# A change to a kernel

A Trainium2 kernel in raw Bass. Each change is traced through the code before it is run; then its result is given, and at the end why.

## The inputs

From the reference program:

~~~python
kernel_name = 'mk_audio_tower_d4_tok_aud1d256_r4_574c9d'
~~~

The reference program's inputs, by name, type and shape:

~~~text
x: float32 [64, 4000]
L0_attn_Wq: float32 [64, 64]
L0_attn_bq: float32 [64]
L0_attn_Wk: float32 [64, 64]
L0_attn_bk: float32 [64]
L0_attn_Wv: float32 [64, 64]
L0_attn_bv: float32 [64]
L0_attn_Wo: float32 [64, 64]
L0_attn_bo: float32 [64]
L0_ffn_Wr: float32 [64, 8]
L0_ffn_br: float32 [8]
L0_ffn_W1: float32 [8, 64, 128]
L0_ffn_b1: float32 [8, 128]
L0_ffn_W2: float32 [8, 128, 64]
L0_ffn_b2: float32 [8, 64]
L0_ffn_gamma: float32 [64]
L0_ffn_beta: float32 [64]
L1_attn_W_Q: float32 [64, 64]
L1_attn_W_K: float32 [64, 64]
L1_attn_W_V: float32 [64, 64]
L1_ffn_ln1_w: float32 [64]
L1_ffn_ln2_w: float32 [64]
L1_ffn_wq: float32 [64, 64]
L1_ffn_wk: float32 [32, 64]
L1_ffn_wv: float32 [32, 64]
L1_ffn_wo: float32 [64, 64]
L1_ffn_router_w: float32 [8, 64]
L1_ffn_w1: float32 [8, 170, 64]
L1_ffn_w2: float32 [8, 64, 170]
L1_ffn_w3: float32 [8, 170, 64]
L2_attn_W_embed: float32 [3, 192, 64]
L2_attn_b_embed: float32 [3, 192]
L2_attn_W_out: float32 [64, 192]
L2_attn_b_out: float32 [64]
L2_ffn_attention_mask: float32 [8, 1, 1, 1024]
L2_ffn_wr: float32 [64, 1]
L2_ffn_br: float32 [1]
L2_ffn_w1: float32 [64, 256]
L2_ffn_b1: float32 [256]
L2_ffn_w2: float32 [256, 64]
L2_ffn_b2: float32 [64]
L3_attn_Wqkv: float32 [64, 1536]
L3_attn_Wout: float32 [512, 64]
L3_attn_bout: float32 [64]
L3_ffn_gate_w: float32 [64, 8]
L3_ffn_gate_b: float32 [8]
L3_ffn_w1: float32 [8, 64, 256]
L3_ffn_b1: float32 [8, 256]
L3_ffn_w2: float32 [8, 256, 64]
L3_ffn_b2: float32 [8, 64]
~~~

## The kernel

This version passes the check below. Parts that the changes do not touch are left out, as marked.

~~~python
import itertools
import math
from contextlib import ExitStack
import numpy as np
import concourse.bass as bass
from concourse import mybir
F32 = mybir.dt.float32
BF16 = mybir.dt.bfloat16
ALU = mybir.AluOpType
ACT = mybir.ActivationFunctionType
AX = mybir.AxisListType
BATCH, SAMPLES = 64, 4000
C = 64
POINTS = 4 * (SAMPLES - 1) + 1
T = (POINTS - 64) // 64 + 1
PT = 125
OFF = T - PT
ROWS = (OFF, PT)
PAIRS = BATCH // 2
# ... lines 20 to 148 left out
    def one(self):
        self.fired += 1
        return self.sem, self.unit
    def after(self, i, k=None):
        k = self.per - 1 if k is None else k
        return self.sem, (i * self.per + (self.per + k + 2)) * self.unit
    def before(self, i):
        return self.sem, (i * self.per + (self.per + 1)) * self.unit
# ... lines 157 to 166 left out
    def one(self, u):
        self.fired += 1
        return self.sems[u], 16
    def after(self, n, u):
        return self.sems[u], (n - u) * (8 * self.per) + 16 * self.per + self.start
    def lagging(self, n, u):
        return self.sems[u], (n - u) * (8 * self.per) + 16
class Stage:
    def __init__(self, pr, name):
        self.pr, self.nc, self.name, self.events, self.ctx = pr, pr.nc, name, {}, ExitStack()
        self.before, self.used = pr.last.events if pr.last else {}, []
# ... lines 178 to 184 left out
    def __exit__(self, *e):
        if e[0] is None:
            self.ctx.__exit__(None, None, None)
        for s in self.events.values():
            if s.fired != s.per and not (s.fired and s.fired % s.per == 0 and s.loops == s.fired // s.per):
                MISCOUNTED[s.key] = s.fired // s.loops
            self.pr.spare += s.sems if isinstance(s, TransferEvents) else [s.sem]
# ... lines 192 to 201 left out
    def held(self, engine):
        gate = self.pr.gates.get(engine.engine)
        if gate is None:
            gate = self.pr.gates[engine.engine] = self.nc.alloc_semaphore(name=f"held_{len(self.pr.gates)}")
        engine.sem_inc(gate, 1)
    def psum(self, name, shape, dt=F32):
        return self.ctx.enter_context(self.nc.psum_tensor(f"{self.name}_{name}", shape, dt))
    def begin(self, sp):
# ... lines 210 to 213 left out
        for s in self.events.values():
            if isinstance(s, TransferEvents):
# ... lines 216 to 222 left out
def bc(ap, n):
    return bass.AP(ap.tensor, ap.offset, [list(x) for x in ap.ap] + [[0, n]])
def bcm(ap, at, n):
    a = [list(x) for x in ap.ap]
    return bass.AP(ap.tensor, ap.offset, a[:at] + [[0, n]] + a[at:])
def load_pair(sp, tile, dram, i, width=C):
    src = dram[bass.ds(i * 2, 2)]
    return [sp.dma_start(tile[:, t, :, :], bass.AP(src.tensor, src.offset + t * OFF * width,
                                                   [[width, PT], [T * width, 2], [1, width]]))
            for t in range(2)]
def store_pair(sp, dram, tile, i, width=C):
    dst = dram[bass.ds(i * 2, 2)]
    return [sp.dma_start(bass.AP(dst.tensor, dst.offset + t * OFF * width,
                                 [[width, ROWS[t]], [T * width, 2], [1, width]]), tile[0:ROWS[t], t, :, :])
            for t in range(2)]
class Norm:
    def __init__(self, st, rows, groups, bodies=1, name="norm"):
        self.rows, self.g = rows, groups
        self.sum = st.sb(name + "_sum", [rows, groups])
        self.xc = st.sb(name + "_centered", [rows, groups, C])
        self.sq = st.sb(name + "_squares", [rows, groups, C])
        self.var = st.sb(name + "_var", [rows, groups])
        self.rstd = st.sb(name + "_rstd", [rows, groups])
# ... lines 246 to 249 left out
        self.powered = st.event(name + "_powered", bodies=bodies)
    def center(self, v, i, x, chain):
# ... lines 252 to 255 left out
        v.tensor_tensor(self.xc[:, :, :], x, bc(self.sum[:, :], C), ALU.add).then_inc(*self.centered.one())
    def scale(self, v, i, k, x, out, eps, chain):
# ... lines 258 to 262 left out
        v.wait_ge(*self.powered.after(i, k))
        return v.tensor_tensor(out, x, bc(self.rstd[:, :], C), ALU.mult)
# ... lines 265 to 267 left out
    def power(self, p, i, k):
        p.wait_ge(*self.variance.after(i, k))
        p.tensor_tensor(self.rstd[:, :], self.var[:, :], self.expo[:, :], ALU.pow).then_inc(*self.powered.one())
# ... lines 271 to 275 left out
def stage_tokenizer(pr, A, h):
# ... lines 277 to 285 left out
    with Stage(pr, "tok") as st:
# ... lines 287 to 317 left out
        def load(sp, s):
# ... lines 319 to 322 left out
            sp.dma_start(xs[:, k, :, :], bass.AP(src.tensor, src.offset, [[BATCH, TAPS], [32 * BATCH, PG],
# ... lines 324 to 327 left out
        def store(sp, c):
            q = pairs(c)
            sp.wait_ge(*out_ready.after(c))
            for w2 in range(2):
                n = min(q.stop, Q - w2) - q.start
                dst = h[:, 2 * q.start + w2:2 * q.start + w2 + 1, :]
                sp.dma_start(bass.AP(dst.tensor, dst.offset, [[T * C, BATCH], [2 * C, n], [1, C]]),
# ... lines 335 to 377 left out
        def _(a):
# ... lines 379 to 381 left out
            for s in range(SLOTS):
                if s < GROUPS:
# ... lines 384 to 386 left out
                    a.activation(poly[:, u, :], pI[:, u, 0:COLS], ACT.Square, bias=bias[:, 0:1], scale=r5)
# ... lines 388 to 390 left out
                    a.activation(gauss[:, u, :], gauss[:, u, :], ACT.Exp, bias=bias[:, 2:3],
                                 scale=-0.5).then_inc(*kernels_done.one())
# ... lines 393 to 406 left out
                for c in chunk_at(s, 5):
# ... lines 408 to 411 left out
                    a.activation(lg[:, q, :], lg[:, q, :], ACT.Exp, scale=-1.0).then_inc(*gap_exp.one())
# ... lines 413 to 415 left out
        def _(v):
# ... lines 417 to 422 left out
            for s in range(SLOTS):
# ... lines 424 to 456 left out
                for c in chunk_at(s, 6):
# ... lines 458 to 464 left out
                    mirror = bass.AP(lo.tensor, lo.offset + NF - 2,
# ... lines 466 to 475 left out
def pipelined(engine, front, main, steps=None):
    for step in [()] if steps is None else [(s,) for s in range(steps)]:
        front(0, 0, *step)
    with engine.Fori(0, PAIRS // 2 - 1) as j:
        for u in range(2):
            n = j * 2 + u
            main(n, u, lambda *step: front(n + 1, 1 - u, *step))
    main(PAIRS - 2, 0, lambda *step: front(PAIRS - 1, 1, *step))
    main(PAIRS - 1, 1, lambda *step: None)
class HalfNorm:
    def __init__(self, st, bodies, name="norm", rows=PT, groups=4, ways=1, about=True):
        self.sum = st.sb(name + "_sum", [rows, groups])
        self.xc = st.sb(name + "_centered", [rows, groups, C])
# ... lines 489 to 492 left out
        self.rstd = st.sb(name + "_rstd", shape)
# ... lines 494 to 501 left out
        self.powered = st.event(name + "_powered", bodies=bodies)
    def sums(self, v, n, x):
# ... lines 504 to 506 left out
    def center(self, g, n, x):
        g.wait_ge(*self.summed.after(n))
        g.tensor_tensor(self.xc[:, :, :], x, bc(self.sum[:, :], C), ALU.add).then_inc(*self.centered.one())
    def square(self, g, n):
        g.wait_ge(*self.centered.after(n))
        g.tensor_tensor(self.sq[:, :, :], self.xc[:, :, :], self.xc[:, :, :], ALU.mult).then_inc(*self.squared.one())
    def square_scalar(self, a, n):
        a.wait_ge(*self.centered.after(n))
        a.activation(self.sq[:, :, :], self.xc[:, :, :], ACT.Square).then_inc(*self.squared.one())
# ... lines 516 to 528 left out
    def power(self, g, n):
        g.wait_ge(*self.variance.after(n))
        whole = (slice(None),) * (2 if self.ways == 1 else 3)
        g.tensor_tensor(self.rstd[whole], self.var[whole], self.expo[whole], ALU.pow).then_inc(*self.powered.one())
    def scale(self, g, n, out, way=0):
        g.wait_ge(*self.powered.after(n))
        rstd = self.rstd[:, :] if self.ways == 1 else self.rstd[:, way, :]
        return g.tensor_tensor(out, self.xc[:, :, :], bc(rstd, C), ALU.mult)
def waves(engine, parts, steps, period=2):
    depth = len(parts)
    def slot(s, u):
        for step in range(steps):
            for k in reversed(range(depth)):
                n = s - k
                if isinstance(n, int) and not 0 <= n < PAIRS:
                    continue
                parts[k](n, (u - k) % period, step)
    whole = (PAIRS - depth + 1) // period
    for s in range(depth - 1):
        slot(s, s % period)
    with engine.Fori(0, whole) as j:
        for u in range(period):
            slot(j * period + (depth - 1 + u), (depth - 1 + u) % period)
    for s in range(depth - 1 + period * whole, PAIRS + depth - 1):
        slot(s, s % period)
def since(n, first):
    return not isinstance(n, int) or n >= first
def upto(n):
    return min(n, PAIRS - 1) if isinstance(n, int) else n
# ... lines 558 to 589 left out
def row(ap):
    return bass.AP(ap.tensor, ap.offset, [[0, 1]] + [list(x) for x in ap.ap])
def every_row(ap, rows):
    return bass.AP(ap.tensor, ap.offset, [[0, rows]] + [list(x) for x in ap.ap])
# ... lines 594 to 599 left out
        self.earlier = st.sb("rank_earlier", [rows, EXPERTS * EXPERTS])
# ... lines 601 to 616 left out
def stage_attention0(pr, A, h, mean_dram):
    H, D = 4, 16
    DV = D + 1
    ROOM = 128 // H
    STEPS, PERIOD = 8, 4
    WAVES, ROUNDS = 12, 8
    with Stage(pr, "att0") as st:
        norm = HalfNorm(st, bodies=WAVES)
        tail = HalfNorm(st, bodies=WAVES, name="tail")
# ... lines 626 to 649 left out
        mean = st.sb("mean", [2 * C, 2 * PAIRS])
# ... lines 651 to 655 left out
        names = """xn_ready xT_done xT_ready qk_done k_ready v_done v_ready s_done max_ready m_done qm_ready
            st_done exp_ready o_done OT_ready turned den_ready ob_ready back oT_ready y_done biased h_ready mean_done
            mean_ready"""
        (xn_ready, xT_done, xT_ready, qk_done, k_ready, v_done, v_ready, s_done, max_ready, m_done, qm_ready,
         st_done, exp_ready, o_done, OT_ready, turned, den_ready, ob_ready, back, oT_ready, y_done, biased, h_ready,
         mean_done, mean_ready) = (st.event(x, bodies=WAVES) for x in names.split())
        mean_stored = st.event("mean_stored", dma=True)
        def nothing(n, u, step):
            pass
        block, before = pr.block, st.before
# ... lines 666 to 692 left out
        pX = st.psum("pX", [128, 512])
# ... lines 694 to 699 left out
            streamed(sp, ahead, keep, store, 6)
        @block.gpsimd
        def _(g):
            g.wait_ge(*st.begun())
            st.held(g)
# ... lines 705 to 716 stand in the diff
                if step == 3:
                    g.wait_ge(*kept.after(n, u % 2))
# ... lines 719 to 729 stand in the diff
        def _(pe):
            pe.wait_ge(*st.begun())
            st.held(pe)
            pe.wait_ge(*before["squares_ready"].after((T + 9) // 10 - 1))
            pe.wait_ge(*const_loaded.after(0))
            pe.wait_ge(*memset_done.after(0))
            def project(w, n, u, at):
                for b in range(2):
                    r = slice(b * C, (b + 1) * C)
# ... lines 739 to 749 stand in the diff
                                           xn[0:ROWS[t], t, :, :].rearrange("p b c -> p (b c)"),
                                           ident[0:ROWS[t], 0:ROWS[t]])
                    ins.then_inc(*xT_done.one())
                if step == 5:
                    pe.wait_ge(*xT_ready.after(n))
# ... lines 755 to 775 left out
            def front(n, u, step):
# ... lines 777 to 799 left out
                if step == 7:
                    pe.wait_ge(*k_ready.after(upto(n + 1)))
# ... lines 802 to 806 left out
            def main(n, u, step):
                if step == 1:
                    pe.wait_ge(*max_ready.after(n))
                    pe.wait_ge(*k_ready.after(upto(n + 1)))
# ... lines 811 to 813 left out
                if step % 2 == 0 and isinstance(n, int) and n == PAIRS - 1:
                    d = step // 2
                    if d % 2 == 0:
                        pe.wait_ge(*qm_ready.after(n, d // 2))
                    pe.wait_ge(*exp_ready.after(n, d - 1))
                    st.held(pe)
                    for t in range(2):
                        for side in range(2):
# ... lines 822 to 831 stand in the diff
                            for hd in range(H):
                                ins = pe.matmul(pO[32 * hd:32 * hd + 32, b * T:(b + 1) * T],
# ... lines 834 to 840 stand in the diff
                    if since(n, 2):
                        pe.wait_ge(*mean_ready.after(n - 2))
                    st.held(pe)
                    for t in range(2):
                        for b in range(2):
                            g = 2 * t + b
# ... lines 847 to 853 stand in the diff
                        ins = pe.matmul(pX[:, t * OFF:t * OFF + ROWS[t]],
# ... lines 855 to 886 stand in the diff
                    a.wait_ge(*qk_done.after(n))
                    a.activation(qT[:, u % 2, :, :], pQ[:, :, 0:T], ACT.Identity, bias=bqk[:, 0:1])
                    a.activation(kT[:, u, :, :], pQ[:, :, T:2 * T], ACT.Identity, bias=bqk[:, 1:2]).then_inc(
                        *k_ready.one())
            def main(n, u, step):
                if step % 2 == 0:
                    d = step // 2
                    hd = 2 * (1 - d % 2)
                    a.wait_ge(*st_done.after(n, d))
                    for side in range(2):
                        ins = a.activation(E[:, u % 2, d // 2, :, hd + side, :],
                                           pS[:, side, 0:2 * T].rearrange("p (t n) -> p t n", t=2), ACT.Exp,
# ... lines 899 to 917 stand in the diff
            st.held(v)
            v.memset(M[:, :, :, :, :], 0.0)
            v.memset(V[:, :, :, :, :], 0.0)
            v.memset(tail.expo[:, :], -0.5)
            v.memset(norm.expo[:, :], -0.5)
            v.wait_ge(*const_loaded.after(0))
            v.tensor_copy(ident16[:, :], ident[:, :]).then_inc(*memset_done.one())
            v.wait_ge(*memset_done.after(0))
            def add_max(n, u, b):
# ... lines 927 to 939 stand in the diff
            def front(n, u, step):
                if step == 7:
                    v.wait_ge(*v_done.after(n))
                    v.tensor_tensor(V[:, u % 2, :, :, 0:DV],
                                    pQ[0:PT, :, T:T + 2 * H * DV].rearrange("p t (h d) -> p t h d", d=DV),
# ... lines 945 to 954 left out
                            "p (t n) -> p t n", t=2), AX.X, ALU.max, negate=True)
                    ins.then_inc(*max_ready.one())
                if step == 3:
                    add_max(n, u, 0)
            def main(n, u, step):
# ... lines 960 to 966 stand in the diff
                    v.wait_ge(*den_ready.after(n))
                    v.wait_ge(*back.before(n))
# ... lines 969 to 985 stand in the diff
        @block.sync
        def _(sp):
            closed(sp, store, stored)
            sp.wait_ge(*mean_ready.after(PAIRS - 1))
            for b in range(2):
                dst = mean_dram[:, b:b + 1]
                sp.dma_start(bass.AP(dst.tensor, dst.offset, [[BATCH, C], [2, PAIRS]]),
                             mean[b * C:(b + 1) * C, :].rearrange("c (n k) -> c n k", k=2)[:, :, b],
                             allow_slow_non_contiguous=True).then_inc(*mean_stored.one())
            sp.wait_ge(*mean_stored.after(0))
def stage_router0(pr, A, mean_dram, extra, gates, chosen):
    capacity = float(math.ceil(BATCH * T * 1.25 / EXPERTS))
    E, B, F = EXPERTS, BATCH, 128
    with Stage(pr, "route") as st:
        mT = st.sb("mean", [C + 1, B])
# ... lines 1001 to 1032 left out
        block, before = pr.block, st.before
# ... lines 1034 to 1052 left out
        def _(pe):
# ... lines 1054 to 1056 left out
            pe.wait_ge(*before["mean_ready"].after(PAIRS - 1))
# ... lines 1058 to 1138 left out
def stage_ffn0(pr, A, h, extra, gates, chosen):
    E, F = EXPERTS, 128
    STEPS, PERIOD, WAVES = 4, 8, 16
    with Stage(pr, "ffn0") as st:
        norm = HalfNorm(st, bodies=WAVES)
# ... lines 1144 to 1173 left out
        def nothing(n, u, step):
            pass
        block, before = pr.block, st.before
# ... lines 1177 to 1184 left out
        def weights_of(sp, n, u):
# ... lines 1186 to 1190 left out
            for b in range(2):
                e = sp.value_load(chosen[0:1, bass.ds(n * 2 + b, 1)], min_val=0, max_val=E * E - 1)
                sp.dma_start(W[:, u, b, :], A["ffn0_pairs"][bass.ds(e, 1)].rearrange(
# ... lines 1194 to 1199 left out
        def slot(sp, i, v):
            if not isinstance(i, int) or i + 2 < PAIRS:
                ahead(sp, i + 2, (v + 2) % PERIOD)
            if not isinstance(i, int) or i < PAIRS:
# ... lines 1204 to 1215 left out
        pX = st.psum("pX", [128, 512])
# ... lines 1217 to 1230 left out
        def _(g):
# ... lines 1232 to 1235 left out
            def pre(n, u, step):
# ... lines 1237 to 1239 left out
            def proj(n, u, step):
                if step == 0:
                    norm.power(g, n)
                if step == 1:
# ... lines 1244 to 1246 left out
                    norm.scale(g, n, g4(xn[:, u % 4, :, :, :])).then_inc(*xn_ready.one())
            def main(n, u, step):
                if step == 0:
# ... lines 1250 to 1253 left out
                    g.tensor_tensor(w2[:, u % 2, :, :, :],
                                    W[:, u % 2, :, 2 * F:2 * F + 2 * C].rearrange("p b (k c) -> p b k c", k=2),
                                    bc(gates[:, bass.ds(n, 1), :, :].rearrange("p o b k -> p (o b) k"), C),
                                    ALU.mult).then_inc(*w2_ready.one())
            def ends(n, u, step):
                if step == 1:
                    g.wait_ge(*t_summed.after(n))
                    if since(n, 2):
                        g.wait_ge(*rstd_in.after(n - 2))
                    g.tensor_tensor(txc[:, u % 2, :, :], acc[:, :, :], bc(tsum[:, :], C), ALU.add).then_inc(
                        *t_centered.one())
# ... lines 1265 to 1268 left out
            waves(g, (pre, proj, main, nothing, ends, last), STEPS, PERIOD)
        @block.tensor
        def _(pe):
# ... lines 1272 to 1307 left out
            def post(n, u, step):
# ... lines 1309 to 1315 left out
            waves(pe, (nothing, proj, main, post, nothing, nothing), STEPS, PERIOD)
        @block.scalar
        def _(a):
            a.wait_ge(*st.begun())
            st.held(a)
            def pre(n, u, step):
                if step == 2:
                    norm.square_scalar(a, n)
            def proj(n, u, step):
                if step == 3:
                    a.wait_ge(*xT_done.after(n))
                    a.wait_ge(*hid_done.before(n))
                    a.activation(xT[:, :], pX[:, 0:T], ACT.Copy).then_inc(*xT_ready.one())
# ... lines 1329 to 1338 left out
            def post(n, u, step):
# ... lines 1340 to 1344 left out
            def ends(n, u, step):
                if step == 2:
                    a.wait_ge(*t_centered.after(n))
                    a.wait_ge(*t_added.before(n))
                    a.activation(tsq[:, :, :], txc[:, u % 2, :, :], ACT.Square).then_inc(*t_squared.one())
            waves(a, (pre, proj, main, post, ends, nothing), STEPS, PERIOD)
        @block.vector
        def _(v):
# ... lines 1353 to 1357 left out
            def pre(n, u, step):
                if step == 0:
                    v.wait_ge(*loaded.after(n, u % 2))
                    norm.sums(v, n, g4(Fi[:, u, :, :, :]))
                if step == 3:
                    norm.spread(v, n, 1e-5)
            def proj(n, u, step):
                if step == 2:
                    if since(n, 2):
                        v.wait_ge(*yT_ready.after(n - 2))
                    v.tensor_copy(own[:, u % 2, :], extra[:, bass.ds(n, 1), :].rearrange(
                        "p o k -> p (o k)")).then_inc(*own_ready.one())
            def post(n, u, step):
# ... lines 1371 to 1380 left out
            def ends(n, u, step):
                if step == 2:
                    v.wait_ge(*t_squared.after(n))
                    v.wait_ge(*t_powered.before(n))
                    v.reduce_sum(tvar[:, :], tsq[:, :, :], AX.X).then_inc(*t_added.one())
                    v.wait_ge(*t_added.after(n))
                    v.tensor_scalar(tvar[:, :], tvar[:, :], 1.0 / C, 1e-5, ALU.mult, ALU.add).then_inc(
                        *t_variance.one())
# ... lines 1389 to 1406 left out
            waves(v, (pre, proj, nothing, post, ends, last), STEPS, PERIOD)
# ... lines 1408 to 1415 left out
def stage_retention1(pr, A, h):
    STEPS, WAVES, ROUNDS = 4, 6, 8
    with Stage(pr, "ret1") as st:
        norm = HalfNorm(st, bodies=WAVES)
# ... lines 1420 to 1440 left out
        def nothing(n, u, step):
            pass
        block, before = pr.block, st.before
# ... lines 1444 to 1471 left out
        pX = st.psum("pX", [128, 512])
# ... lines 1473 to 1480 left out
        def _(g):
# ... lines 1482 to 1484 left out
            def even(n, u, step):
# ... lines 1486 to 1488 left out
                if step == 3:
                    norm.power(g, n)
            def turn_in(n, u, step):
                if step == 0:
                    g.wait_ge(*xT_done.before(n))
                    norm.scale(g, n, g4(xn[:, :, :, :])).then_inc(*xn_ready.one())
# ... lines 1495 to 1501 left out
            waves(g, (nothing, even, turn_in, proj, nothing), STEPS)
        @block.tensor
        def _(pe):
# ... lines 1505 to 1557 left out
            waves(pe, (nothing, nothing, turn_in, proj, main), STEPS)
        @block.scalar
        def _(a):
# ... lines 1561 to 1565 left out
            def turn_in(n, u, step):
                if step == 3:
                    a.wait_ge(*xT_done.after(n))
                    a.wait_ge(*v_done.before(n))
                    a.activation(xT[:, :], pX[:, 0:T], ACT.Copy).then_inc(*xT_ready.one())
            def proj(n, u, step):
                if step == 1:
# ... lines 1573 to 1575 left out
                    a.activation(V[:, u, :, :, :].rearrange("p t b c -> p (t b c)"), pV[:, 0:4 * C],
                                 ACT.Copy).then_inc(*v_ready.one())
            waves(a, (nothing, even, turn_in, proj, nothing), STEPS)
        @block.vector
        def _(v):
# ... lines 1581 to 1585 left out
            def pre(n, u, step):
# ... lines 1587 to 1618 left out
def stage_attention1(pr, A, h, hx_dram, flatT_dram, mix_dram):
    H, D, KV = 4, 16, 2
# ... lines 1621 to 1623 left out
    STEPS, PERIOD, WAVES = 8, 4, 12
    with Stage(pr, "att1") as st:
        norm = HalfNorm(st, bodies=WAVES, ways=2)
        tail = HalfNorm(st, bodies=WAVES, name="tail", about=False)
# ... lines 1628 to 1682 left out
        def nothing(n, u, step):
            pass
        block, before = pr.block, st.before
# ... lines 1686 to 1730 left out
        pX = st.psum("pX", [128, 512])
# ... lines 1732 to 1754 left out
        def _(g):
# ... lines 1756 to 1759 left out
            def pre(n, u, step):
# ... lines 1761 to 1763 left out
                if step == 5:
                    norm.power(g, n)
                    g.wait_ge(*xT_done.before(n))
                    norm.scale(g, n, g4(xg[:, :, :, :]), 1).then_inc(*xg_ready.one())
            def proj(n, u, step):
                if step == 0:
                    if since(n, PERIOD):
                        g.wait_ge(*x2_ready.after(n - PERIOD))
                    norm.scale(g, n, g4(x[:, u, :, :, :]), 0).then_inc(*x_ready.one())
# ... lines 1773 to 1780 left out
            def ends(n, u, step):
                if step == 1:
                    g.wait_ge(*x2_ready.after(n))
                    g.wait_ge(*kept.after(n, u % 2))
                    g.wait_ge(*stored.lagging(n, u % 2))
                    st.held(g)
                    g.tensor_tensor(g4(H1[:, u % 2, :, :, :]), g4(X[:, u % 2, :, :, :]), x2[:, :, :],
                                    ALU.add).then_inc(*h_ready.one())
                if step == 2:
                    tail.power(g, n)
                    g.wait_ge(*flT_done.before(n))
                    g.wait_ge(*tail.powered.after(n))
                    g.tensor_tensor(fl[:, :, :], x2[:, :, :], bc(tail.rstd[:, :], C), ALU.mult).then_inc(
                        *fl_ready.one())
# ... lines 1795 to 1803 left out
        def _(pe):
# ... lines 1805 to 1821 left out
            def pre(n, u, step):
                if step == 7:
                    pe.wait_ge(*xg_ready.after(n))
                    pe.wait_ge(*xT_ready.before(n))
                    if since(n, 4):
                        pe.wait_ge(*OT_ready.after(n - 4))
# ... lines 1828 to 1871 left out
            def front(n, u, step):
# ... lines 1873 to 1898 left out
                if step == 7:
                    pe.wait_ge(*max_ready.after(n, 1))
                    pe.wait_ge(*rot_ready.after(upto(n + 1), 1))
# ... lines 1902 to 1904 left out
            def main(n, u, step):
                if step == 1:
                    pe.wait_ge(*max_ready.after(n))
                    pe.wait_ge(*rot_ready.after(upto(n + 1), 1))
# ... lines 1909 to 1921 left out
            def post(n, u, step):
                if step == 1:
                    pe.wait_ge(*exp_ready.after(n))
                    pe.wait_ge(*OT_ready.before(n))
                    pe.wait_ge(*xT_ready.after(upto(n + 3)))
# ... lines 1927 to 1941 left out
                if step == 3:
                    pe.wait_ge(*OT_ready.after(n))
# ... lines 1944 to 1965 left out
            def ends(n, u, step):
                if step == 5:
                    pe.wait_ge(*fl_ready.after(n))
                    pe.wait_ge(*flT_ready.before(n))
                    pe.wait_ge(*OT_ready.after(upto(n + 1)))
                    pe.wait_ge(*xT_ready.after(upto(n + 4)))
                    if since(n, 2):
                        pe.wait_ge(*mixT_ready.after(n - 2))
                    st.held(pe)
                    turned_rows(pO, fl[:, :, :].rearrange("p (t b) c -> p t (b c)", t=2)).then_inc(*flT_done.one())
            def last(n, u, step):
                if step == 1:
                    pe.wait_ge(*flT_ready.after(n))
                    pe.wait_ge(*l_shifted.before(n))
                    pe.wait_ge(*x2_ready.after(upto(n + 1)))
# ... lines 1981 to 1985 left out
            def mixed(n, u, step):
                if step == 3:
                    pe.wait_ge(*mix_ready.after(n))
                    pe.wait_ge(*mixT_ready.before(n))
                    pe.wait_ge(*OT_ready.after(upto(n + 3)))
                    pe.wait_ge(*xT_ready.after(upto(n + 6)))
                    pe.wait_ge(*flT_ready.after(upto(n + 1)))
# ... lines 1993 to 1997 left out
        def _(a):
# ... lines 1999 to 2001 left out
            def pre(n, u, step):
                if step == 3:
                    norm.square_scalar(a, n)
                if step == 7:
                    a.wait_ge(*xT_done.after(n))
                    a.activation(xT[:, u % 2, :], pO[:, 0:T], ACT.Copy, scale=ln[:, 0:1]).then_inc(*xT_ready.one())
            def front(n, u, step):
                if step == 0:
                    a.wait_ge(*v_done.after(n))
                    a.activation(V[:, u, :, :, 0:D].rearrange("p t g d -> p (t g) d"),
                                 pQ[0:PT, 0, 0:4 * KV * D].rearrange("p (g d) -> p g d", d=D),
                                 ACT.Copy).then_inc(*v_ready.one())
            def main(n, u, step):
                if step % 2 == 0:
# ... lines 2016 to 2018 left out
                    a.activation(EX[:, u % 2, d // 2, hd:hd + 2, :], pS[:, 0:2, 0:LOW], ACT.Exp,
                                 scale=D ** -0.5).then_inc(*exp_ready.one())
            def post(n, u, step):
                if step == 1:
                    a.wait_ge(*o_done.after(n))
                    a.activation(OT[:, :, :].rearrange("p b t -> p (b t)"), pO[:, 0:2 * T], ACT.Copy).then_inc(
                        *OT_ready.one())
                if step == 5:
                    a.wait_ge(*back.after(n))
                    a.activation(oT[:, :], pX[:, 0:T], ACT.Copy).then_inc(*oT_ready.one())
            def ends(n, u, step):
                if step == 0:
                    a.wait_ge(*x2_ready.after(n))
                    a.activation(tail.sq[:, :, :], x2[:, :, :], ACT.Square).then_inc(*tail.squared.one())
                if step == 5:
                    a.wait_ge(*flT_done.after(n))
                    a.wait_ge(*handed_on.lagging(n, u % 2))
                    st.held(a)
                    a.activation(flT[:, u % 2, :], pO[:, 0:T], ACT.Copy, scale=ln[:, 1:2]).then_inc(
                        *flT_ready.one())
# ... lines 2039 to 2042 left out
            def mixed(n, u, step):
                if step == 3:
# ... lines 2045 to 2047 left out
                    a.activation(mixT[:, u % 2, :], pO[0:2 * E, 0:T], ACT.Copy).then_inc(*mixT_ready.one())
            waves(a, (pre, nothing, front, main, post, ends, last, mixed), STEPS, PERIOD)
        @block.vector
        def _(v):
# ... lines 2052 to 2078 left out
            def pre(n, u, step):
# ... lines 2080 to 2091 left out
            def front(n, u, step):
# ... lines 2093 to 2106 left out
            def post(n, u, step):
# ... lines 2108 to 2121 left out
            def ends(n, u, step):
                if step == 1:
                    tail.spread(v, n, 1e-6)
# ... lines 2125 to 2182 left out
        self.st = st
# ... lines 2184 to 2208 left out
def stage_experts1(pr, A, h, hx_dram, flatT_dram, mix_dram):
    E, NCH = EXPERTS, 12
    with Stage(pr, "moe1") as st:
# ... lines 2212 to 2234 left out
        h_ready = st.event("h_ready", bodies=BODIES)
        block, before = pr.block, st.before
# ... lines 2237 to 2288 left out
        def _(g):
            g.wait_ge(*st.begun())
            st.held(g)
            def front(n, u):
# ... lines 2293 to 2301 left out
        def _(pe):
# ... lines 2303 to 2307 left out
            def front(n, u, k):
# ... lines 2309 to 2357 left out
        def _(a):
            a.wait_ge(*st.begun())
            st.held(a)
            def front(n, u, k):
                a.wait_ge(*gate_done.after(n, k))
                a.activation(sl[:, k % 3, :, :], pH[:, k % 3, :, 0:T], ACT.Silu).then_inc(*silu_ready.one())
            def main(n, u, ahead):
                for step in range(NCH):
                    ahead(step)
                    if step == 6:
                        a.wait_ge(*y_done.after(n))
                        a.activation(yT[:, :], pY[:, 0:T], ACT.Copy).then_inc(*yT_ready.one())
            pipelined(a, front, main, steps=NCH)
        @block.vector
        def _(v):
            v.wait_ge(*st.begun())
            st.held(v)
            def front(n, u, k):
# ... lines 2376 to 2396 left out
def stage_attention2(pr, A, h):
# ... lines 2398 to 2400 left out
    STEPS, PERIOD, WAVES, ROUNDS = 5, 6, 14, 8
    GR = 2 * HEADS
    EVEN = TH // 16 * 16
    with Stage(pr, "att2") as st:
        norm = HalfNorm(st, bodies=WAVES, rows=TH, groups=GR)
# ... lines 2406 to 2438 left out
        def nothing(n, u, step):
# ... lines 2440 to 2445 left out
        block, before = pr.block, st.before
# ... lines 2447 to 2470 left out
        pX = st.psum("pX", [128, 512])
# ... lines 2472 to 2488 left out
        def _(g):
# ... lines 2490 to 2502 left out
            def turn_in(n, u, step):
                if step == 2:
# ... lines 2505 to 2508 left out
                    norm.scale(g, n, g4(xn[:, u % 2, :, :, :])).then_inc(*xn_ready.one())
# ... lines 2510 to 2517 left out
        def _(pe):
# ... lines 2519 to 2580 left out
            def ends(n, u, step):
                if step == 1:
                    pe.wait_ge(*exp_ready.after(n))
                    pe.wait_ge(*pt_ready.before(n))
                    st.held(pe)
                    for g in range(GR):
                        ins = pe.transpose(pP[:, g * TH:(g + 1) * TH], P[:, u % 2, g, :], ident[0:TH, 0:TH])
                    ins.then_inc(*pt_done.one())
                if step == 3:
                    pe.wait_ge(*pt_ready.after(n))
                    pe.wait_ge(*v_ready.after(n))
                    pe.wait_ge(*o_ready.before(n))
                    st.held(pe)
                    for b in range(2):
                        for hd in range(HEADS):
                            g = b * HEADS + hd
                            at = (2 * hd + b) * C
                            ins = pe.matmul(pO[:, at:at + C], PTr[:, g * TH:(g + 1) * TH],
                                            V[:, u % 2, b, hd * C:(hd + 1) * C], start=True, stop=True)
                    ins.then_inc(*o_done.one())
            waves(pe, (nothing, nothing, turn_in, proj, soft, ends), STEPS, PERIOD)
        @block.scalar
        def _(a):
# ... lines 2604 to 2609 left out
            def turn_in(n, u, step):
                if step == 4:
                    a.wait_ge(*xT_done.after(n))
                    a.activation(xT[:, u % 2, :], pX[:, 0:T], ACT.Copy).then_inc(*xT_ready.one())
            def proj(n, u, step):
                if step == 4:
# ... lines 2616 to 2618 left out
                    a.activation(V[:, u % 2, :, :], pV[:, :, 0:HEADS * C], ACT.Copy).then_inc(*v_ready.one())
# ... lines 2620 to 2633 left out
        def _(v):
# ... lines 2635 to 2652 left out
            def pre(n, u, step):
# ... lines 2654 to 2672 left out
            def ends(n, u, step):
                if step == 1:
                    v.wait_ge(*pt_done.after(n))
                    v.wait_ge(*o_done.before(n))
                    v.tensor_copy(PTr[:, :], pP[:, 0:GR * TH]).then_inc(*pt_ready.one())
                if step == 2:
                    v.wait_ge(*o_ready.before(n))
                    v.reciprocal(rden[:, :], den[:, u % 2, :, :].rearrange("p n b -> p (n b)")).then_inc(
                        *den_ready.one())
                if step == 3:
                    v.wait_ge(*den_ready.after(n))
                    v.wait_ge(*h_ready.before(n))
                    v.wait_ge(*o_done.after(n))
                    v.tensor_tensor(tmp[:, :, :], pO[:, 0:GR * C].rearrange("p (g c) -> p g c", g=GR),
                                    bc(rden[:, :], C), ALU.mult).then_inc(*o_ready.one())
                    v.wait_ge(*o_ready.after(n))
                    v.wait_ge(*base_ready.after(n))
                    v.wait_ge(*stored.lagging(n, u % 2))
                    st.held(v)
                    v.tensor_tensor(g4(H1[:, u % 2, :, :, :]), tmp[:, :, :], g4(base[:, u, :, :, :]),
                                    ALU.add).then_inc(*h_ready.one())
# ... lines 2694 to 2698 left out
def stage_depths2(pr, A, h):
    F, KEEP = 256, int(0.5 * T) - 1
    STEPS, WAVES, ROUNDS = 5, 6, 8
    with Stage(pr, "mod2") as st:
        norm = HalfNorm(st, bodies=WAVES)
# ... lines 2704 to 2725 left out
        def nothing(n, u, step):
# ... lines 2727 to 2737 left out
        block, before = pr.block, st.before
# ... lines 2739 to 2771 left out
        pX = st.psum("pX", [128, 512])
# ... lines 2773 to 2781 left out
        def _(g):
# ... lines 2783 to 2789 left out
            def turn_in(n, u, step):
                if step == 1:
# ... lines 2792 to 2795 left out
                    norm.scale(g, n, g4(xn[:, u, :, :, :])).then_inc(*xn_ready.one())
# ... lines 2797 to 2873 left out
        def _(a):
# ... lines 2875 to 2880 left out
            def turn_in(n, u, step):
                if step == 3:
                    a.wait_ge(*xT_done.after(n))
                    a.wait_ge(*hid_done.before(n))
                    a.activation(xT[:, :], pX[:, 0:T], ACT.Copy).then_inc(*xT_ready.one())
# ... lines 2886 to 2907 left out
        def _(v):
# ... lines 2909 to 2913 left out
            def pre(n, u, step):
# ... lines 2915 to 2952 left out
def stage_attention3(pr, A, h):
    H, D, KNN = 8, 64, 32
    HP = H // 2
    STEPS, PLACES = 2 * HP, 6
    WAVES = 6
    SCALE = D ** -0.5
    TAKEN = -3.0e38
    with Stage(pr, "att3") as st:
        norm = HalfNorm(st, bodies=WAVES)
# ... lines 2962 to 2970 left out
        both = st.sb("both", [2 * C, 2 * C])
# ... lines 2972 to 3003 left out
        def nothing(n, u, x):
# ... lines 3005 to 3007 left out
        block, before = pr.block, st.before
# ... lines 3009 to 3044 left out
        def _(g):
# ... lines 3046 to 3048 left out
            def pre(n, u, x):
                s, place = divmod(x, PLACES)
                if place == 5:
# ... lines 3052 to 3058 left out
                    if s == 5:
                        g.wait_ge(*xT_done.before(n))
                        norm.scale(g, n, g4(xn[:, :, :, :])).then_inc(*xn_ready.one())
# ... lines 3062 to 3065 left out
            def scale(n, j, c):
# ... lines 3067 to 3073 left out
            def post(n, u, x):
# ... lines 3075 to 3079 left out
        def _(pe):
# ... lines 3081 to 3097 left out
            def pre(n, u, x):
# ... lines 3099 to 3199 left out
            def post(n, u, x):
# ... lines 3201 to 3216 left out
        def _(a):
# ... lines 3218 to 3221 left out
            def pre(n, u, x):
                s, place = divmod(x, PLACES)
                if place == 5 and s == 6:
                    a.wait_ge(*xT_done.after(n))
                    a.activation(xT[:, u, :], pQ[:, 0, 0:T], ACT.Copy).then_inc(*xT_ready.one())
            def proj(n, u, x):
                s, place = divmod(x, PLACES)
                if place == 3 and s < 5:
                    a.wait_ge(*qk_done.after(n, s))
                    a.activation(qT[:, u, s, :, :] if s < HP else kT[:, u, :, :], pQ[:, :, 0:T],
                                 ACT.Copy).then_inc(*qk_ready.one())
                if place == 5 and s in (2, 3):
# ... lines 3234 to 3236 left out
                    a.activation(V[:, u, s - 2, 0, :], pQ[0:PT, 0, :], ACT.Copy).then_inc(*v0_ready.one())
# ... lines 3238 to 3245 left out
            def evict(n, j, c):
                a.wait_ge(*pt_done.after(n, 2 * j + c))
                a.wait_ge(*o_done.after(n, j - 2))
                a.activation(PTr[:, j % 2, c, :], pP[0:PT, 0:2 * T], ACT.Copy).then_inc(*pt_ready.one())
# ... lines 3250 to 3262 left out
            def post(n, u, x):
# ... lines 3264 to 3272 left out
        def _(v):
# ... lines 3274 to 3294 left out
            def pre(n, u, x):
# ... lines 3296 to 3357 left out
            def post(n, u, x):
# ... lines 3359 to 3373 left out
def stage_switch3(pr, A, h, mix_dram, out):
# ... lines 3375 to 3378 left out
    STEPS, PLACES, PERIOD = E, 5, 4
    WAVES, ROUNDS = 8, 12
    with Stage(pr, "sw3") as st:
        norm = HalfNorm(st, bodies=WAVES)
# ... lines 3383 to 3395 left out
        upto_f = st.sb("upto", [PT, PT])
# ... lines 3397 to 3428 left out
        def nothing(n, u, x):
            pass
        block, before = pr.block, st.before
# ... lines 3432 to 3480 left out
        pX = st.psum("pX", [128, 512])
# ... lines 3482 to 3513 left out
        def _(g):
# ... lines 3515 to 3517 left out
            def pre(n, u, x):
                s, place = divmod(x, PLACES)
                if place == 3:
# ... lines 3521 to 3527 left out
                    if s == 6:
                        g.wait_ge(*xT_done.before(n))
                        norm.scale(g, n, g4(xn[:, :, :, :])).then_inc(*xn_ready.one())
# ... lines 3531 to 3539 left out
            def post(n, u, x):
# ... lines 3541 to 3545 left out
        def _(pe):
# ... lines 3547 to 3624 left out
            def post(n, u, x):
# ... lines 3626 to 3638 left out
        def _(a):
# ... lines 3640 to 3642 left out
            def gate(n, u, x):
# ... lines 3644 to 3646 left out
                if s == 0:
                    a.wait_ge(*xT_done.after(n))
                    a.activation(xT[:, u, :], pX[:, 0:T], ACT.Copy).then_inc(*xT_ready.one())
# ... lines 3650 to 3653 left out
                if s == 6:
# ... lines 3655 to 3657 left out
                    a.activation(coefT[:, u % 2, :], pX[0:2 * E, 0:T], ACT.Copy).then_inc(*coefT_ready.one())
# ... lines 3659 to 3668 left out
        def _(v):
# ... lines 3670 to 3680 left out
            def pre(n, u, x):
# ... lines 3682 to 3745 left out
            def post(n, u, x):
# ... lines 3747 to 3788 left out
def build(nc, A, out):
    h = nc.dram_tensor("h_stream", [BATCH, T, C], F32, kind="Internal").ap()
    mean = nc.dram_tensor("token_mean", [C, BATCH], F32, kind="Internal").ap()
# ... lines 3792 to 3826 left out
    both = np.zeros((36, (T + 1) // 2, 2, 64), f)
# ... lines 3828 to 3962 left out
~~~

## The check

Each version is built for the chip and then run in the instruction-level simulator with its race detector on. The run must end, and the outputs must be finite and agree with the reference within bounds. A version can fail by a data race, a semaphore race, a deadlock, NaN or inf, wrong values, a read of memory that it has not written, or a refusal by the build. The simulator fills memory that was never written with NaN and refuses most reads of bytes that still belong to an earlier tile.

## Change 1, to the kernel above

~~~diff
--- before.py
+++ after.py
@@ -705,12 +705,13 @@
             g.wait_ge(*memset_done.after(0))
             g.wait_ge(*const_loaded.after(0))
             def pre(n, u, step):
-                if step == 3:
+                if step == 1:
                     g.wait_ge(*xn_ready.before(n))
                     norm.center(g, n, g4(F[:, u % 2, :, :, :]))
+                if step == 6:
+                    norm.power(g, n)
             def proj(n, u, step):
                 if step == 0:
-                    norm.power(g, n)
                     g.wait_ge(*xT_done.before(n))
                     norm.scale(g, n, g4(xn[:, :, :, :])).then_inc(*xn_ready.one())
             def post(n, u, step):
@@ -719,11 +720,11 @@
                     own = g4(X[:, u % 2, :, :, :])
                     g.tensor_tensor(own, own, bcm(bo[:, :], 1, 4), ALU.add).then_inc(*biased.one())
             def ends(n, u, step):
-                if step == 2:
+                if step == 4:
                     g.wait_ge(*mean_done.before(n))
                     tail.center(g, n, g4(H1[:, u % 2, :, :, :]))
                     tail.square(g, n)
-                if step == 6:
+                if step == 7:
                     tail.power(g, n)
             waves(g, (pre, proj, nothing, nothing, post, ends, nothing), STEPS, PERIOD)
         @block.tensor
@@ -739,11 +740,11 @@
                     ins = pe.matmul(pQ[:, b, at:at + T], w[r, :], xT[r, u % 2, :], start=True, stop=True)
                 return ins
             def proj(n, u, step):
-                if step == 3:
+                if step == 1:
                     pe.wait_ge(*xn_ready.after(n))
                     pe.wait_ge(*xT_ready.before(n))
-                    if since(n, 3):
-                        pe.wait_ge(*OT_ready.after(n - 3))
+                    if since(n, 4):
+                        pe.wait_ge(*OT_ready.after(n - 4))
                     st.held(pe)
                     for t in range(2):
                         ins = pe.transpose(pO[:, t * OFF:t * OFF + ROWS[t]],
@@ -822,10 +823,10 @@
                             ins = by_key(n, u, d, side, t)
                     ins.then_inc(*st_done.one())
             def post(n, u, step):
-                if step == 1:
+                if step == 3:
                     pe.wait_ge(*exp_ready.after(n))
                     pe.wait_ge(*OT_ready.before(n))
-                    pe.wait_ge(*xT_ready.after(upto(n + 2)))
+                    pe.wait_ge(*xT_ready.after(upto(n + 3)))
                     st.held(pe)
                     for b in range(2):
                         for kt in range(2):
@@ -834,7 +835,7 @@
                                                 V[0:ROWS[kt], u % 2, kt, b * H + hd, :],
                                                 E[0:ROWS[kt], u % 2, b, kt, hd, :], start=(kt == 0), stop=(kt == 1))
                     ins.then_inc(*o_done.one())
-                if step == 3:
+                if step == 5:
                     pe.wait_ge(*OT_ready.after(n))
                     if since(n, 1):
                         pe.wait_ge(*h_ready.after(n - 1))
@@ -847,7 +848,7 @@
                             ins = pe.transpose(pX[0:PT, g * 128:(g + 1) * 128], OT[:, b, t * OFF:t * OFF + PT],
                                                ident[:, :])
                     ins.then_inc(*turned.one())
-                if step == 5:
+                if step == 7:
                     pe.wait_ge(*ob_ready.after(n))
                     st.held(pe)
                     for t in range(2):
@@ -855,32 +856,37 @@
                                         ob[0:ROWS[t], 2 * t * H:2 * (t + 1) * H, :].rearrange("p g d -> p (g d)"),
                                         ident16[0:ROWS[t], 0:ROWS[t]], start=True, stop=True)
                     ins.then_inc(*back.one())
-                if step == 7:
+            def sum_up(n):
+                pe.wait_ge(*tail.powered.after(n))
+                st.held(pe)
+                for t in range(2):
+                    ins = pe.matmul(pX[:, 256:258],
+                                    tail.xc[0:ROWS[t], 2 * t:2 * t + 2, :].rearrange("p g c -> p (g c)"),
+                                    tail.rstd[0:ROWS[t], 2 * t:2 * t + 2], start=(t == 0), stop=(t == 1))
+                ins.then_inc(*mean_done.one())
+            def ends(n, u, step):
+                if step == 1:
                     pe.wait_ge(*oT_ready.after(n))
                     st.held(pe)
                     for t in range(2):
                         ins = pe.matmul(pX[0:PT, t * 2 * C:(t + 1) * 2 * C], oT[:, t * OFF:t * OFF + PT], wo[:, :],
                                         start=True, stop=True)
                     ins.then_inc(*y_done.one())
+                    if since(n, 1):
+                        sum_up(n - 1)
             def sums(n, u, step):
-                if step == 1:
-                    pe.wait_ge(*tail.powered.after(n))
+                if step == 1 and isinstance(n, int) and n == PAIRS - 1:
+                    pe.wait_ge(*h_ready.after(n))
                     pe.wait_ge(*mean_ready.before(n))
-                    pe.wait_ge(*h_ready.after(upto(n + 1)))
-                    st.held(pe)
-                    for t in range(2):
-                        ins = pe.matmul(pX[:, 256:258],
-                                        tail.xc[0:ROWS[t], 2 * t:2 * t + 2, :].rearrange("p g c -> p (g c)"),
-                                        tail.rstd[0:ROWS[t], 2 * t:2 * t + 2], start=(t == 0), stop=(t == 1))
-                    ins.then_inc(*mean_done.one())
-            waves(pe, (nothing, proj, front, main, post, nothing, sums), STEPS, PERIOD)
+                    sum_up(n)
+            waves(pe, (nothing, proj, front, main, post, ends, sums), STEPS, PERIOD)
         @block.scalar
         def _(a):
             a.wait_ge(*st.begun())
             st.held(a)
             a.wait_ge(*const_loaded.after(0))
             def pre(n, u, step):
-                if step == 5:
+                if step == 3:
                     norm.square_scalar(a, n)
             def proj(n, u, step):
                 if step == 5:
@@ -899,19 +905,25 @@
                                            scale=D ** -0.5)
                     ins.then_inc(*exp_ready.one())
             def post(n, u, step):
-                if step == 1:
+                if step == 3:
                     a.wait_ge(*o_done.after(n))
                     a.activation(OT[:, :, :].rearrange("p b t -> p (b t)"), pO[:, 0:2 * T], ACT.Copy).then_inc(
                         *OT_ready.one())
-                if step == 5:
+                if step == 7:
                     a.wait_ge(*back.after(n))
                     a.activation(oT[:, :], pX[:, 0:T], ACT.Copy).then_inc(*oT_ready.one())
+            def take(n):
+                a.wait_ge(*mean_done.after(n))
+                a.activation(mean[:, bass.ds(n * 2, 2)], pX[:, 256:258], ACT.Copy,
+                             scale=1.0 / T).then_inc(*mean_ready.one())
+            def ends(n, u, step):
+                if step == 3 and since(n, 1):
+                    a.wait_ge(*h_ready.after(n))
+                    take(n - 1)
             def sums(n, u, step):
-                if step == 1:
-                    a.wait_ge(*mean_done.after(n))
-                    a.activation(mean[:, bass.ds(n * 2, 2)], pX[:, 256:258], ACT.Copy,
-                                 scale=1.0 / T).then_inc(*mean_ready.one())
-            waves(a, (pre, proj, nothing, main, post, nothing, sums), STEPS, PERIOD)
+                if step == 3 and isinstance(n, int) and n == PAIRS - 1:
+                    take(n)
+            waves(a, (pre, proj, nothing, main, post, ends, sums), STEPS, PERIOD)
         @block.vector
         def _(v):
             v.wait_ge(*st.begun())
@@ -927,13 +939,13 @@
                 v.wait_ge(*m_done.after(n, b))
                 v.tensor_tensor(qmT[:, b, :], pQ[:, b, 0:T], qT[:, u % 2, b, :], ALU.add).then_inc(*qm_ready.one())
             def pre(n, u, step):
-                if step == 3:
+                if step == 1:
                     v.wait_ge(*loaded.after(n, u % 2))
                     norm.sums(v, n, g4(F[:, u % 2, :, :, :]))
-                if step == 7:
+                if step == 5:
                     norm.spread(v, n, 1e-5)
             def proj(n, u, step):
-                if step == 3:
+                if step == 1:
                     v.wait_ge(*xT_done.after(n))
                     v.tensor_scalar(xT[:, u % 2, :], pO[:, 0:T], -10000.0, 10000.0, ALU.max, ALU.min).then_inc(
                         *xT_ready.one())
@@ -960,7 +972,7 @@
                 if step == 1:
                     add_max(n, u, 1)
             def post(n, u, step):
-                if step == 3:
+                if step == 5:
                     v.wait_ge(*turned.after(n))
                     o = pX[0:PT, :].rearrange("p (g d) -> p g d", d=32)
                     v.reciprocal(rden[:, :], o[:, :, D]).then_inc(*den_ready.one())
@@ -969,17 +981,19 @@
                     v.tensor_tensor(ob[:, :, :], o[:, :, 0:D], bc(rden[:, :], D), ALU.mult).then_inc(
                         *ob_ready.one())
             def ends(n, u, step):
-                if step == 0:
+                if step == 2:
                     v.wait_ge(*y_done.after(n))
+                    if since(n, 1):
+                        v.wait_ge(*mean_done.after(n - 1))
                     v.wait_ge(*stored.lagging(n, u % 2))
                     v.wait_ge(*biased.after(n))
                     v.tensor_tensor(g4(H1[:, u % 2, :, :, :]), g4(X[:, u % 2, :, :, :]),
                                     pX[0:PT, 0:4 * C].rearrange("p (g c) -> p g c", g=4), ALU.add).then_inc(
                         *h_ready.one())
-                if step == 1:
+                if step == 3:
                     v.wait_ge(*h_ready.after(n))
                     tail.sums(v, n, g4(H1[:, u % 2, :, :, :]))
-                if step == 5:
+                if step == 6:
                     tail.spread(v, n, 1e-5)
             waves(v, (pre, proj, front, main, post, ends, nothing), STEPS, PERIOD)
         yield
~~~

### Trace

1. The diff, in its order.
 - gpsimd `pre`/`proj`: `norm.center` moves from step 3 to 1, and `norm.power` from `proj` step 0 to `pre` step 6 (`norm.xc`, `norm.rstd`, `powered`).
 - gpsimd `ends`: `tail.center`/`square` 2→4, `tail.power` 6→7.
 - PE `proj`: 3→1, guard `OT_ready.after(n - 3)` becomes `n - 4` (pO, xT_done).
 - PE `post`: o_done 1→3 with `xT_ready.after(upto(n + 3))`; turned 3→5; back 5→7 (pO, pX).
 - PE y matmul goes to `ends` step 1, followed by `sum_up(n - 1)`; `sums` keeps only n = 31.
 - ACT: norm square 5→3, OT 1→3, oT 5→7, mean copy to `ends` step 3 for n-1, last one in `sums`.
 - DVE: sums 3→1, spread 7→5, xT 3→1, den/ob 3→5, H1 add 0→2 with a new `mean_done.after(n - 1)`, tail sums 1→3, tail spread 5→6.

2. Slot geometry. `waves` with depth 7, period 4: `whole` = 26 // 4 = 6; slots 0..5 unrolled, 6..29 looped, 30..37 unrolled. In slot s, each step runs sums(s-6), ends(s-5), post(s-4), main(s-3), front(s-2), proj(s-1), pre(s).

3. Do the counts of mean_done and mean_ready still match `WAVES` = 12? `ends` is traced in slot 5 (n=0, skipped by `since(n, 1)`), four loop bodies, and slots 30..36 (n=25..31): 11 firings. `sums` at n=31 adds one: 12. Same for `take`. Increments stay in order 0..31, so `after(n)` names the right one, and `after(31)` in sync is met by the last `take`.

4. pO, one bank (2*249 = 498 columns). Does proj(n) overwrite an OT source still being read? proj(n) is slot n+1 step 1; post(n-3) is now slot n+1 step 3, later on PE. The last earlier user is post(n-4) in slot n, and `OT_ready.after(n - 4)` covers ACT's read. For n=4, slot 5, it names post(0), slot 4. In the other direction, post(n) at slot n+4 step 3 follows proj(n+3) at step 1; `xT_ready.after(upto(n + 3))` covers DVE's read. At slot 33, post(29) asks for 31, already made. The new offsets agree with the new order.

5. xT[u%2]: DVE writes xT(n) after xT_done(n), in slot n+1 step 1. Printed readers of xT(n-2) sit in proj (slot n-1); front (slot n) lies partly in left-out lines. Both precede the transposes on PE, and the Trainium skill's TensorE page says matmuls start and complete in program order, so xT_done(n) covers them.

6. V[u%2] and E[u%2] are now read two steps later, slot n+4 step 3. Can DVE's V(n+2) copy, slot n+4 step 7, pass that read, if its v matmul (left out) comes early? On the DVE queue, post(n) step 5 stands before it with `v.wait_ge(*turned.after(n))`; turned(n) is issued by PE after the o matmuls and behind OT_ready(n), itself behind o_done(n). Closed without the hidden line. E(n+2) is written by ACT in slot n+5, after ACT's own `o_done.after(n)` in slot n+4.

7. pX, one bank. A middle pair, n=10. Slot 14 step 5: turned(10) waits h_ready(9) and mean_ready(8); ACT `take(8)` is in ends(9), slot 14 step 3. DVE reads o, ob_ready(10), back(10) at step 7, ACT makes oT(10). Slot 15 step 1: y(10) waits oT_ready(10) and writes columns 0:256; `sum_up(9)` writes 256:258. DVE's H1 add reads the bank only after y_done(10) and mean_done(9), so the PE write does not collide. ACT's `take(9)` waits h_ready(10), so ACT and DVE do not read together. turned(11), slot 15 step 5, waits h_ready(10) and mean_ready(9).

8. `sum_up` lost `mean_ready.before(n)` except at the end. Is columns 256:258 free at `sum_up(n-1)`? turned(n), earlier on PE, waited mean_ready(n-2). For n=1 no earlier sum exists. For n=0, DVE skips mean_done and turned(1) waits h_ready(0).

9. Accumulation: `sum_up`'s start clears the bank's bits after the y matmuls. Those are single start/stop matmuls whose data stays, by the skill's PSUM page; the t=1 sum then adds to t=0 with no matmul between. H1 reads intact y values.

10. Tail end. Slot 36: y(31), `sum_up(30)`, H1(31), `take(30)`, tail chain 31. Slot 37 step 1: PE waits h_ready(31), mean_ready(30), tail.powered(31); `take(31)` at step 3 waits mean_done(31). No pX reader overlaps.

11. Single buffers. `tail.xc`/`rstd`: gpsimd ends(n) step 4 waits mean_done(n-1), issued at step 1. `norm.rstd`: power(n) follows center(n), which waited xn_ready(n-1), the end of scale(n-1)'s read. `norm.xc` has the same wait. `norm.sq`: square(n) follows centered(n), which follows xn_ready(n-1) and variance(n-1). oT: y(n-1) is slot n+4 step 1, before back(n) at step 7, which ACT waits for. OT: o_done(n) follows turned(n-1) on PE.

12. Cycle check within a slot. PE 1 needs oT and tail.powered from the previous slot, and xn_ready from gpsimd step 0. DVE 2 needs PE 1 and biased from the previous slot. ACT 3 needs DVE 2, PE 3 (exps of the previous slot, xT from DVE 1) and gpsimd 1. PE 5 needs ACT 3 and DVE 2; DVE 5 needs PE 5 and ACT 3. gpsimd 4 needs DVE 3 and PE 1; DVE 6 needs gpsimd 4; gpsimd 6 and 7 need DVE 5 and 6. Every edge points forward. The SP order in `streamed` is left out; h_ready(n) stays in slot n+5, so no wait printed here turns against it.

13. Weighing: no fault follows from the printed lines. The riskiest new access is `sum_up(n - 1)` writing pX beside the y result, closed by `v.wait_ge(*mean_done.after(n - 1))`, by `a.wait_ge(*h_ready.after(n))` and by turned's wait on `mean_ready.after(n - 2)`. The forecast is a pass, with left-out front and streaming lines as the remaining doubt.

Verdict before the run: it passes the check (chance of passing: 88 in 100).

### Result

The version passed the check. It also gave the right result on a Trainium2 chip.

## Why change 1 passed

A near version failed with a data race:

~~~text
PsumBankConflict: PSUM bank conflict (core 0): PE WRITE(att0_pX) and the earlier Activation READ(att0_pX) both use PSUM bank 0, partitions 0-31, and nothing orders them: the earlier instruction is Activation instruction #562 and engine PE is only synchronized with Activation instructions through #561.
Prior Instruction I-3466 : ACT Activation wait:S[att0_mean_done]>=33 out=[dt.float32@att0_mean_set+60:[[64, 128], [1, 2]]] in=[dt.float32@att0_pX_set+256:[[512, 128], [1, 2]], 0, 0.004016064257028112, 0] func=ActivationFunctionType.Copy  update:S[att0_mean_ready]++1
[cut]
~~~

From that version to this one:

~~~diff
--- before.py
+++ after.py
@@ -878,4 +878,5 @@
                 if step == 1 and isinstance(n, int) and n == PAIRS - 1:
                     pe.wait_ge(*h_ready.after(n))
+                    pe.wait_ge(*mean_ready.before(n))
                     sum_up(n)
             waves(pe, (nothing, proj, front, main, post, ends, sums), STEPS, PERIOD)
~~~

The weakest place is the last pair's sum. While pairs still flow, `sum_up(n - 1)` may overwrite `pX[:, 256:258]` because the `turned` matmuls, earlier on PE, waited `pe.wait_ge(*mean_ready.after(n - 2))`, so ACT's previous `take` is over. After pair 31's `turned`, in slot 35, which covers only `take(29)`, no such wait comes again. Slot 36 issues `sum_up(30)`. Slot 37 issues `sum_up(31)`, and there `pe.wait_ge(*mean_ready.before(n))` with n = 31 waits for `take(30)`.

The near version lacks exactly that line. Its message names the ACT read of `att0_pX` at +256 that writes `mean` at +60, which is column 2 * 30, so `take(30)`; its wait `att0_mean_done` >= 33 is `after(30)` with one increment per pair. PE was synchronized only through ACT #561, and that read is #562. The waits left, `h_ready.after(31)` and `tail.powered.after(31)`, run over DVE and gpsimd and say nothing about `take(30)`. The Trainium skill's PSUM page gives the deciding rule: two engines on the same bank and 32-partition quadrant at once collide, so guard by bank and quadrant. In the passing version the bank is also ordered between ACT and DVE by `a.wait_ge(*h_ready.after(n))` before `take(n - 1)`.

The trace in hindsight. The forecast was right. Steps 8 and 10 decided it. Step 8 found `mean_ready(n-2)`, waited before `turned`, as the cover for the running sums; step 10 found that slot 37 waits `mean_ready(30)`, the very line whose absence the near run punished. Step 3's count recomputes: four loop bodies, seven unrolled firings and one in `sums` make 12.

Step 5 rested partly on left-out lines of `front`, step 11 on the left-out `spread`, and step 12 left the order in `streamed` open. The pass settles in the simulator that these raise no race or deadlock, and the chip run gave the right result.

To carry over. When a PSUM reader's release is inherited from a later pair's wait on the same engine, follow the drain slots, where no later pair comes, and check that the last writer carries its own wait for the previous reader.
